# A change to a kernel

A Trainium2 kernel in Tile for eight cores. Each change is traced through the code before it is run; then its result is given, and at the end why.

## The inputs

From the reference program:

~~~python
kernel_name = 'mk_vit_tower_d1_tok_img256_r4_34f72c'
~~~

The reference program's inputs, by name, type and shape, before any split over the cores:

~~~text
x: bfloat16 [16, 1, 128, 512]
L0_tok_W: bfloat16 [64, 64]
L0_tok_b: bfloat16 [64]
L0_tok_pos_embed: bfloat16 [1, 1024, 64]
L0_attn_Wk: bfloat16 [64, 64]
L0_attn_bk: bfloat16 [64]
L0_attn_Wq: bfloat16 [64, 64]
L0_attn_bq: bfloat16 [64]
L0_attn_Wv: bfloat16 [64, 64]
L0_attn_bv: bfloat16 [64]
L0_attn_Wr: bfloat16 [64, 64]
L0_attn_br: bfloat16 [64]
L0_ffn_gate_w: bfloat16 [64, 16]
L0_ffn_gate_b: bfloat16 [16]
L0_ffn_w1: bfloat16 [16, 64, 128]
L0_ffn_w2: bfloat16 [16, 64, 128]
L0_ffn_w3: bfloat16 [16, 128, 64]
~~~

## The kernel

This version passes the check below.

~~~python
from concourse import mybir, bass
from concourse.libnrt import PhysicalAddress
from concourse.replica_groups import get_dma_mask_from_physical, logical_to_physical_core_id
BF = mybir.dt.bfloat16
F32 = mybir.dt.float32
ALU = mybir.AluOpType
ACT = mybir.ActivationFunctionType
AX = mybir.AxisListType
EPS = 1e-5
def input_shard_spec():
    return {"x": (("core_a", "core_b", "hbm"), None, None, None)}
def kernel(tc, ins, outs):
    nc = tc.nc
    out = outs[0]
    from contextlib import ExitStack
    with ExitStack() as st:
        cp = st.enter_context(tc.tile_pool(name="const", bufs=1))
        wp = st.enter_context(tc.tile_pool(name="work", bufs=1))
        rp = st.enter_context(tc.tile_pool(name="rot", bufs=3))
        hp = st.enter_context(tc.tile_pool(name="hps", bufs=1, space=bass.MemoryType.PSUM))
        ps = st.enter_context(tc.tile_pool(name="ps", bufs=6, space=bass.MemoryType.PSUM))
        ET = mybir.EngineType
        st.enter_context(tc.manual_schedule(engines={ET.PE, ET.DVE, ET.Activation, ET.Pool}))
        def bank(dt=F32):
            return ps.tile([128, 512 if dt == F32 else 1024], dt, tag="b", name="b")
        X = cp.tile([128, 8, 128], BF, name="X")
        xs = ins["x"].rearrange("i o (m r) (q f) -> (i o m) q r f", r=8, q=4)
        wst = cp.tile([64, 5, 64], BF, name="wst")
        bqr = cp.tile([1, 64], BF, name="bqr")
        bqb = cp.tile([128, 1], BF, name="bqb")
        bvc = cp.tile([65, 1], BF, name="bvc")
        wrb = cp.tile([65, 64], BF, name="wrb")
        pos = cp.tile([65, 1024], BF, name="pos")
        gw = cp.tile([128, 16], BF, name="gw")
        gb = cp.tile([1, 16], BF, name="gb")
        w1 = cp.tile([128, 16, 128], BF, name="w1")
        w2 = cp.tile([128, 16, 128], BF, name="w2")
        w3 = cp.tile([128, 16, 64], BF, name="w3")
        for q, eng in enumerate((nc.gpsimd, nc.sync, nc.scalar, nc.sync)):
            eng.dma_start(out=X[q:128:4, :, :], in_=xs[:, q, :, :])
        nc.scalar.dma_start(out=wst[:, 0, :], in_=ins["L0_tok_W"][:, :])
        nc.scalar.dma_start(out=pos[0:64, :], in_=ins["L0_tok_pos_embed"].rearrange("o (c j) e -> (o c) (j e)", j=16))
        nc.scalar.preload_act_table_set("natural_log_exp_and_others")
        nc.sync.dma_start(out=pos[64:65, :].rearrange("o (j e) -> o j e", e=64),
                          in_=ins["L0_tok_b"][None, None, :].to_broadcast([1, 16, 64]))
        nc.sync.dma_start(out=wst[:, 1, :], in_=ins["L0_attn_Wk"][:, :])
        nc.sync.dma_start(out=wst[:, 2, :], in_=ins["L0_attn_Wq"][:, :])
        nc.sync.dma_start(out=wst[:, 3, :], in_=ins["L0_attn_Wv"][:, :])
        nc.sync.dma_start(out=wst[:, 4, :], in_=ins["L0_attn_Wr"][:, :])
        nc.sync.dma_start(out=bqr[:], in_=ins["L0_attn_bq"][None, :])
        nc.sync.dma_start(out=bqb[0:64, :], in_=ins["L0_attn_bq"][:, None])
        nc.sync.dma_start(out=bqb[64:128, :], in_=ins["L0_attn_bq"][:, None])
        nc.sync.dma_start(out=bvc[0:64, :], in_=ins["L0_attn_bv"][:, None])
        nc.sync.dma_start(out=wrb[64:65, :], in_=ins["L0_attn_br"][None, :])
        nc.sync.dma_start(out=gb[:], in_=ins["L0_ffn_gate_b"][None, :])
        nc.sync.dma_start(out=gw[0:64, :], in_=ins["L0_ffn_gate_w"][:, :])
        nc.sync.dma_start(out=gw[64:128, :], in_=ins["L0_ffn_gate_w"][:, :])
        for t, n in ((w1, "L0_ffn_w1"), (w2, "L0_ffn_w2")):
            sw = ins[n].rearrange("e d h -> d e h")
            nc.sync.dma_start(out=t[0:64], in_=sw)
            nc.sync.dma_start(out=t[64:128], in_=sw)
        nc.sync.dma_start(out=w3[:], in_=ins["L0_ffn_w3"].rearrange("e h o -> h e o"))
        ones = cp.tile([128, 128], BF, name="ones")
        nc.vector.memset(ones[:], 1.0)
        idf = cp.tile([128, 128], F32, name="idf")
        nc.vector.memset(idf[:], 1.0)
        epst = cp.tile([128, 1], F32, name="epst")
        nc.vector.memset(epst[:], EPS)
        nc.vector.memset(bvc[64:65, :], 1.0)
        mask = cp.tile([128, 16, 8], BF, name="mask")
        nc.vector.memset(mask[:], 1.0)
        sel = cp.tile([128, 8, 128], BF, name="sel")
        nc.vector.memset(sel[:], 1.0)
        id2 = cp.tile([65, 2, 64], BF, name="id2")
        nc.vector.memset(id2[64:65], 1.0)
        bd = cp.tile([128, 4, 128], BF, name="bd")
        nc.vector.memset(bd[:], 0.0)
        selT = cp.tile([128, 1152], BF, name="selT")
        nc.vector.memset(selT[:], 0.0)
        gwf = cp.tile([128, 2, 16], F32, name="gwf")
        nc.vector.memset(gwf[:], 0.0)
        M = cp.tile([128, 128], BF, name="M")
        nc.vector.memset(M[:], 0.0)
        idh = cp.tile([128, 128], BF, name="idh")
        every = [cp.tile([128, 8, 256 if p else 512], BF, name=f"every{p}") for p in range(4)]
        rows = [slice(0, 128), slice(0, 128), slice(0, 64), slice(64, 128)]
        nc.gpsimd.affine_select(out=idf[:], in_=idf[:], compare_op=ALU.is_equal, fill=0.0, base=0,
                                pattern=[[-1, 128]], channel_multiplier=1)
        idb = cp.tile([128, 128], BF, name="idb")
        nc.vector.tensor_copy(idb[:], idf[:])
        nc.vector.tensor_scalar(idh[:], idf[:], 0.5, None, op0=ALU.mult)
        nc.vector.tensor_copy(id2[0:64], idb[0:64, 0:64][:, None, :].to_broadcast([64, 2, 64]))
        wst2 = cp.tile([64, 5, 2, 64], BF, name="wst2")
        nc.gpsimd.affine_select(out=mask[:], in_=mask[:], compare_op=ALU.is_ge, fill=0.0, base=0,
                                pattern=[[-8, 16], [0, 8]], channel_multiplier=1)
        nc.gpsimd.affine_select(out=mask[:], in_=mask[:], compare_op=ALU.is_ge, fill=0.0, base=7,
                                pattern=[[8, 16], [0, 8]], channel_multiplier=-1)
        nc.gpsimd.affine_select(out=sel[:], in_=sel[:], compare_op=ALU.is_ge, fill=0.0, base=7,
                                pattern=[[-128, 8], [-1, 128]], channel_multiplier=8)
        nc.gpsimd.affine_select(out=sel[:], in_=sel[:], compare_op=ALU.is_ge, fill=0.0, base=0,
                                pattern=[[128, 8], [1, 128]], channel_multiplier=-8)
        nc.gpsimd.tensor_copy(selT[:].rearrange("p (c x) -> p c x", x=144)[:, :, 0:16],
                              mask[:, :, 0][:, None, :].to_broadcast([128, 8, 16]))
        nc.gpsimd.tensor_copy(wst2[:, 1:5], wst[:, 1:5, None, :].to_broadcast([64, 4, 2, 64]))
        bqc = cp.tile([128, 1], F32, name="bqc")
        wrT = cp.tile([128, 64], BF, name="wrT")
        nc.vector.tensor_copy(wst2[:, 0:1], wst[:, 0:1, None, :].to_broadcast([64, 1, 2, 64]))
        maskf = mask[:].rearrange("p a b -> p (a b)")
        def warm(n):
            t = bank()
            for _ in range(n):
                nc.tensor.matmul(t[:], ones[:], ones[:][:, None, :].to_broadcast([128, 4, 128]), start=True, stop=True)
        def prep(lo, hi):
            wps = bank(BF)
            for i in range(lo, hi):
                nc.tensor.transpose(wps[:, i * 64:(i + 1) * 64],
                                    wst2[:, i, :, :].rearrange("p a b -> p (a b)"), idb[0:64, 0:64])
            wv = wps[:, 0:320].rearrange("p (i o) -> p i o", o=64)
            m = min(hi, 4)
            eng = nc.vector.tensor_copy if lo == 0 else nc.scalar.copy
            eng(bd[0:64, lo:m, 0:64], wv[0:64, lo:m, :])
            eng(bd[64:128, lo:m, 64:128], wv[64:128, lo:m, :])
            return wv
        warm(9)
        XT = wp.tile([128, 8, 128], BF, name="XT")
        Xr = wp.tile([128, 16, 8, 8], BF, name="Xr")
        xv = X[:].rearrange("p r (j c) -> p j r c", c=8)
        for i in range(2):
            nc.vector.tensor_copy(Xr[:, 8 * i:8 * i + 8], xv[:, 8 * i:8 * i + 8])
        prep(0, 1)
        h = [bank() for i in range(2)]
        xps = [bank(BF) for i in range(2)]
        for j2 in range(8):
            nc.tensor.transpose(xps[j2 // 4][:, (j2 % 4) * 128:(j2 % 4 + 1) * 128],
                                Xr[:, 2 * j2:2 * j2 + 2].rearrange("p j r c -> p (j r c)"), idb[:])
        for i in range(2):
            nc.vector.tensor_copy(XT[:, 4 * i:4 * i + 4, :].rearrange("p a b -> p (a b)"), xps[i][:, 0:512])
        for i in range(2):
            for j2 in range(4):
                nc.tensor.matmul(h[i][:, j2 * 128:(j2 + 1) * 128], XT[:, 4 * i + j2, :], bd[:, 0, :],
                                 start=(j2 == 0), stop=False, skip_group_check=True)
            nc.tensor.matmul(h[i][:], id2[:].rearrange("p a b -> p (a b)"), pos[:, i * 512:(i + 1) * 512],
                             start=False, stop=True, skip_group_check=True)
        class Norm:
            def load(self, src):
                self.src = src
                self.hc = rp.tile([128, 8, 64], F32, name="hc")
                nc.scalar.copy(self.hc[:], src)
            def squares(self):
                self.sq = rp.tile([128, 8, 64], F32, name="sq")
                nc.scalar.activation(self.sq[:], self.src, ACT.Square)
            def sums(self):
                self.s = rp.tile([128, 8], F32, name="s")
                nc.vector.tensor_reduce(self.s[:], self.hc[:], AX.X, ALU.add)
            def mean(self):
                self.m = rp.tile([128, 8], F32, name="m")
                nc.vector.tensor_scalar(self.m[:], self.s[:], 1.0 / 64, None, op0=ALU.mult)
                self.m2 = rp.tile([128, 8], F32, name="m2")
                nc.vector.scalar_tensor_tensor(self.m2[:], self.s[:], 1.0 / 4096, self.s[:], ALU.mult, ALU.mult)
            def center(self, xc):
                self.xc = xc
                nc.gpsimd.tensor_tensor(xc, self.hc[:], self.m[:][:, :, None].to_broadcast([128, 8, 64]), ALU.subtract)
            def square(self):
                self.ss = rp.tile([128, 8], F32, name="ss")
                nc.vector.tensor_reduce(self.ss[:], self.sq[:], AX.X, ALU.add)
            def var(self):
                v = rp.tile([128, 8], F32, name="v")
                nc.vector.scalar_tensor_tensor(v[:], self.ss[:], 1.0 / 64, self.m2[:], ALU.mult, ALU.subtract)
                lnv = rp.tile([128, 8], F32, name="lnv")
                nc.scalar.activation(lnv[:], v[:], ACT.Ln, bias=epst[:])
                self.r = rp.tile([128, 8], F32, name="r")
                nc.scalar.activation(self.r[:], lnv[:], ACT.Exp, scale=-0.5)
            def scale(self, dst, eng=None):
                (eng or nc.vector).tensor_tensor(dst, self.xc, self.r[:][:, :, None].to_broadcast([128, 8, 64]), ALU.mult)
        warm(3)
        xc = wp.tile([128, 16, 64], F32, name="xc")
        xnb = wp.tile([128, 16, 64], BF, name="xnb")
        ln = [Norm(), Norm()]
        for i in range(2):
            ln[i].load(h[i][:].rearrange("p (j e) -> p j e", e=64))
            ln[i].squares()
        h2 = [hp.tile([128, 2, 4, 64], F32, name=f"h2_{i}") for i in range(2)]
        for i in range(2):
            for a in range(2):
                nc.tensor.matmul(h2[i][64 * a:64 * a + 64], id2[:, 0, :],
                                 pos[:, None, (8 * a + 4 * i) * 64:(8 * a + 4 * i + 4) * 64].to_broadcast([65, 2, 256]),
                                 start=True, stop=False, skip_group_check=True)
            for jp in range(2):
                for img in range(2):
                    for a in range(2):
                        nc.tensor.matmul(h2[i][64 * a:64 * a + 64, img, 2 * jp:2 * jp + 2, :],
                                         XT[:, 4 * a + 2 * i + jp, 64 * img:64 * img + 64], bd[:, 0, :],
                                         start=False, stop=False, skip_group_check=True)
        wv = prep(1, 5)
        warm(7)
        ln[0].sums()
        ln[0].mean()
        ln[0].center(xc[:, 0:8, :])
        ln[0].square()
        ln[1].sums()
        ln[0].var()
        ln[1].mean()
        ln[1].center(xc[:, 8:16, :])
        ln[1].square()
        ln[1].var()
        for i in range(2):
            ln[i].scale(xnb[:, 8 * i:8 * i + 8, :])
        nc.scalar.copy(wrT[:], wv[:, 4, :])
        nc.scalar.copy(wrb[0:64, :], wv[0:64, 4, :])
        xnbf = xnb[:].rearrange("p j e -> p (j e)")
        xn = wp.tile([128, 16, 64], F32, name="xn")
        xlo = wp.tile([128, 16, 64], BF, name="xlo")
        for i in range(2):
            hs = slice(8 * i, 8 * i + 8)
            ln[i].scale(xn[:, hs, :], nc.gpsimd)
            nc.gpsimd.tensor_tensor(xlo[:, hs, :], xn[:, hs, :], xnb[:, hs, :], ALU.subtract)
            if i == 0:
                nc.gpsimd.tensor_copy(bqc[:], bqb[:])
        nc.gpsimd.tensor_copy(gwf[0:64, 0, :], gw[0:64, :])
        nc.gpsimd.tensor_copy(gwf[64:128, 1, :], gw[64:128, :])
        for p in range(4):
            nc.gpsimd.memset(every[p][rows[p], 1:8, :].bitcast(F32), 0.0)
        cc = st.enter_context(tc.collective(replica_groups=[list(range(8))], shared_outs=[e[r] for e, r in zip(every, rows)], sems=4))
        nqm = wp.tile([128, 8, 16], BF, name="nqm")
        kmx = wp.tile([128, 2], F32, name="kmx")
        vT = wp.tile([128, 8, 128], BF, name="vT")
        qps, kps, vps = [bank(), bank()], [], []
        for i in range(2):
            nc.tensor.matmul(qps[i][:], ones[0:1, :], bqr[:, None, :].to_broadcast([1, 8, 64]),
                             start=True, stop=False, skip_group_check=True)
        for i in range(2):
            qp = qps[i]
            for c in range(4):
                s0 = (4 * i + c) * 128
                nc.tensor.matmul(qp[:, c * 128:(c + 1) * 128], xnbf[:, s0:s0 + 128], bd[:, 2, :],
                                 start=False, stop=True, skip_group_check=True)
            nc.vector.tensor_reduce(nqm[:, 4 * i:4 * i + 4, :],
                                    qp[:].rearrange("p (c g k) -> p c g k", g=16, k=8), AX.X, ALU.max, negate=True)
            kp = bank()
            nc.tensor.matmul(kp[:], bd[:, 1, :], xnbf[:, i * 512:(i + 1) * 512], start=True, stop=True)
            kps.append(kp)
        def values(i):
            vp = bank()
            for c in range(4):
                s0 = (4 * i + c) * 128
                nc.tensor.matmul(vp[:, c * 128:(c + 1) * 128], xnbf[:, s0:s0 + 128], bd[:, 3, :],
                                 start=(c == 0), stop=True, skip_group_check=True)
            vps.append(vp)
        values(0)
        values(1)
        nqps = bank(BF)
        nc.tensor.transpose(nqps[:, 0:128], nqm[:].rearrange("p c g -> p (c g)"), idb[:])
        nqT = wp.tile([128, 128], BF, name="nqT")
        nc.scalar.copy(nqT[:], nqps[:, 0:128])
        for i in range(2):
            nc.vector.tensor_reduce(kmx[:, i:i + 1], kps[i][:], AX.X, ALU.max)
        nkm = wp.tile([128, 1], F32, name="nkm")
        nc.vector.tensor_reduce(nkm[:], kmx[:], AX.X, ALU.max, negate=True)
        eQ = wp.tile([128, 1024], BF, name="eQ")
        Qn = wp.tile([128, 1024], BF, name="Qn")
        for i in range(2):
            qp = bank()
            nc.tensor.matmul(qp[:], bd[:, 2, :], xnbf[:, i * 512:(i + 1) * 512], start=True, stop=False,
                             skip_group_check=True)
            for c in range(4):
                nc.tensor.matmul(qp[:, c * 128:(c + 1) * 128], sel[:, 4 * i + c, :], nqT[:],
                                 start=False, stop=True, skip_group_check=True)
            nc.scalar.activation(eQ[:, i * 512:(i + 1) * 512], qp[:], ACT.Exp, bias=bqc[:])
        for i in range(2):
            nc.vector.tensor_copy(vT[:, 4 * i:4 * i + 4, :].rearrange("p a b -> p (a b)"), vps[i][:])
        def addT(lhs, rhs, i):
            lv = lhs.rearrange("c (p j) -> c p j", j=16)
            for j4 in range(4):
                for a in range(2):
                    nc.tensor.matmul(h2[i][64 * a:64 * a + 64, :, j4, :], lv[:, :, 8 * a + 4 * i + j4], rhs,
                                     start=False, stop=False, skip_group_check=True)
        def bias(i):
            nc.tensor.matmul(h2[i][:], bvc[:].to_broadcast([65, 128]),
                             wrb[:, None, :].to_broadcast([65, 8, 64]), start=False, stop=False, skip_group_check=True)
        xlof = xlo[:].rearrange("p j e -> p (j e)")
        for i in range(2):
            addT(xnbf, idb[:], i)
        sps = bank()
        for c in range(8):
            nc.tensor.matmul(sps[:, 0:128], selT[:, c * 128:(c + 1) * 128], eQ[:, c * 128:(c + 1) * 128],
                             start=(c == 0), stop=(c == 7))
        eKo = wp.tile([128, 1024], BF, name="eKo")
        eK = wp.tile([128, 8, 128], BF, name="eK")
        ks = wp.tile([128, 2], F32, name="ks")
        kst = wp.tile([128, 1], F32, name="kst")
        rk = wp.tile([128, 1], F32, name="rk")
        ekp = [bank(BF), bank(BF)]
        for i in range(2):
            nc.scalar.activation(eKo[:, i * 512:(i + 1) * 512], kps[i][:], ACT.Exp, bias=nkm[:], accum_out=ks[:, i:i + 1])
        lq = wp.tile([128, 128], F32, name="lq")
        rq = wp.tile([128, 128], BF, name="rq")
        nc.scalar.activation(lq[:], sps[:, 0:128], ACT.Ln)
        nc.scalar.activation(rq[:], lq[:], ACT.Exp, scale=-1.0)
        for i in range(2):
            for c in range(4):
                s0 = (4 * i + c) * 128
                nc.tensor.transpose(ekp[i][:, c * 128:(c + 1) * 128], eKo[:, s0:s0 + 128], idb[:])
            nc.vector.tensor_copy(eK[:, 4 * i:4 * i + 4, :].rearrange("p a b -> p (a b)"), ekp[i][:, 0:512])
            if i == 0:
                bias(0)
                bias(1)
        nc.vector.tensor_tensor(kst[:], ks[:, 0:1], ks[:, 1:2], ALU.add)
        qbs = []
        for i in range(2):
            qb = bank()
            qbs.append(qb)
            for c in range(4):
                nc.tensor.matmul(qb[:, c * 128:(c + 1) * 128], sel[:, 4 * i + c, :], rq[:],
                                 start=(c == 0), stop=True, skip_group_check=True)
        def normQ(i):
            nc.vector.tensor_tensor(Qn[:, i * 512:(i + 1) * 512], eQ[:, i * 512:(i + 1) * 512], qbs[i][:], ALU.mult)
        cps = bank()
        for c in range(8):
            nc.tensor.matmul(cps[:, 0:128], vT[:, c, :], eK[:, c, :], start=(c == 0), stop=(c == 7))
        normQ(0)
        addT(xlof, idb[:], 0)
        cT = wp.tile([128, 128], BF, name="cT")
        nc.vector.tensor_tensor(cT[:], cps[:, 0:128], maskf, ALU.mult)
        nc.vector.reciprocal(rk[:], kst[:])
        normQ(1)
        mps = bank()
        nc.tensor.matmul(mps[:, 0:64], cT[:], wrT[:], start=True, stop=True)
        addT(xlof, idb[:], 1)
        for img in range(2):
            r = slice(64 * img, 64 * img + 64)
            nc.scalar.activation(M[r, r], mps[r, 0:64], ACT.Copy, scale=rk[r])
        gps = bank()
        nc.tensor.matmul(gps[:, 0:16], ones[0:64, :], gw[0:64, :], start=True, stop=True, skip_group_check=True)
        nc.tensor.matmul(gps[:, 16:32], ones[0:1, :], gb[:], start=False, stop=True, skip_group_check=True)
        Gb = cp.tile([128, 2, 1, 16], F32, name="Gb")
        nc.vector.tensor_copy(Gb[:].rearrange("p a o e -> p (a o e)"), gps[:, 0:32])
        for i in range(2):
            addT(Qn[:], M[:], i)
        h = h2
        own = [None] + [cp.tile([128, 256], BF, name=f"own{p}") for p in range(1, 4)]
        o = [own[p][rows[p]] if p else every[0][:, 0, :] for p in range(4)]
        ov = out.rearrange("(r m) (c a i j) e -> a i m c r (j e)", m=2, a=2, i=2, j=4)
        def core0(arm):
            phys = logical_to_physical_core_id(arm.logical - arm.logical % 8, arm.node_id_4)
            return PhysicalAddress.from_phys(phys, node_id=arm.node_id_4)
        def finished(p):
            cols = slice(0, 8) if p == 0 else slice(0, 4) if p == 1 else slice(4, 8)
            nc.scalar.copy(o[p], hv2[p > 0][rows[p], cols, :].rearrange("p j e -> p (j e)"))
        def gather(p):
            r = rows[p]
            if p:
                for a in range(r.start // 64, r.stop // 64):
                    (nc.scalar if p > 1 else nc.sync).dma_start(out=ov[a, 1, min(p - 1, 1), :, 0], in_=own[p][64 * a:64 * a + 64])
            for arm in tc.SwitchCoreId([ET.Pool], n=512):
                rank, to = arm.logical % 8, core0(arm)
                if rank:
                    cc.remote_dma(every[p][r, rank, :], o[p], remote_sem=cc.sems[p], pid=to.pnc, routing_id=to.rid,
                                  dma_engine_mask=get_dma_mask_from_physical(arm.pa.phys, to.phys))
                else:
                    cc.wait_entry_barrier(synchronizes=[every[p][r]])
                    inc = 0
                    for q in range(1, 8):
                        phys = logical_to_physical_core_id(arm.logical + q, arm.node_id_4)
                        inc += bin(get_dma_mask_from_physical(phys, to.phys)).count("1")
                    cc.wait_inc(cc.sems[p], inc, acquire=[every[p][r]])
            for a in range(r.start // 64, r.stop // 64):
                if p:
                    eng = nc.scalar if p == 3 else nc.sync
                    eng.dma_start(out=ov[a, 1, min(p - 1, 1), :, 1:8], in_=every[p][64 * a:64 * a + 64, 1:8, :])
                else:
                    for m in range(2):
                        nc.sync.dma_start(out=ov[a, 0, m, :, :],
                                          in_=every[0][64 * a:64 * a + 64, :, m * 256:(m + 1) * 256])
        dp = st.enter_context(tc.tile_pool(name="dram", bufs=1, space=bass.MemoryType.DRAM))
        NPE = 6
        xTf, xTb, dbc, x2, gates, lps = [], [], [], [], [], []
        for i in range(2):
            xTf.append(wp.tile([128, 512], F32, name=f"xTf{i}"))
            xTb.append(wp.tile([128, 512], BF, name=f"xTb{i}"))
            dbc.append(wp.tile([128, 16, 512], BF, name=f"dbc{i}"))
            x2.append(wp.tile([128, 8, 64], BF, name=f"x2_{i}"))
            gates.append(wp.tile([128, 8, 16], BF, name=f"gates{i}"))
        ths, ges, Ls, mG, pbs = {}, {}, {}, {}, {}
        def raw(i):
            tp = bank()
            hf = n2[i].hc[:].rearrange("p j e -> p (j e)")
            for j2 in range(4):
                nc.tensor.transpose(tp[:, j2 * 128:(j2 + 1) * 128], hf[:, j2 * 128:(j2 + 1) * 128], idf[:])
            nc.scalar.copy(xTf[i][:], tp[:])
        def turn(i):
            tp = bank(BF)
            x2f = x2[i][:].rearrange("p j e -> p (j e)")
            for j2 in range(4):
                nc.tensor.transpose(tp[:, j2 * 128:(j2 + 1) * 128], x2f[:, j2 * 128:(j2 + 1) * 128], idb[:])
            return lambda: nc.scalar.copy(xTb[i][:], tp[:, 0:512])
        def logits(i):
            lps.append(bank())
            for j2 in range(4):
                nc.tensor.matmul(lps[i][:, j2 * 32:(j2 + 1) * 32], xTf[i][:, j2 * 128:(j2 + 1) * 128],
                                 gwf[:].rearrange("p a b -> p (a b)"), start=(j2 == 0), stop=True, skip_group_check=True)
        def offset(i):
            mG[i] = rp.tile([128, 8, 16], F32, name="mG")
            nc.gpsimd.tensor_tensor(mG[i][:], n2[i].m[:][:, :, None].to_broadcast([128, 8, 16]),
                                    Gb[:, 0].to_broadcast([128, 8, 16]), ALU.mult)
        def normed(i, part):
            if part == 0:
                Ls[i] = rp.tile([128, 8, 16], F32, name="Ls")
                nc.vector.tensor_tensor(Ls[i][:], lps[i][:, 0:128].rearrange("p (j e) -> p j e", e=16), mG[i][:],
                                        ALU.subtract)
            elif part == 1:
                nc.vector.tensor_tensor(Ls[i][:], Ls[i][:], n2[i].r[:][:, :, None].to_broadcast([128, 8, 16]), ALU.mult)
            else:
                nc.vector.tensor_tensor(Ls[i][:], Ls[i][:], Gb[:, 1].to_broadcast([128, 8, 16]), ALU.add)
        mxs, tss = {}, {}
        def top(i):
            mxs[i] = mx = rp.tile([128, 8, 8], F32, name="mx")
            for j in range(8):
                nc.vector.max(mx[:, j, :], Ls[i][:, j, :])
        def gating_a(i, fill=()):
            fill = list(fill) + [lambda: None] * 3
            Lv, mx = Ls[i][:], mxs[i]
            sm = rp.tile([128, 8], F32, name="sm")
            nc.vector.tensor_tensor(sm[:], mx[:, :, 0], mx[:, :, 1], ALU.add)
            fill[0]()
            tss[i] = t = rp.tile([128, 8, 16], F32, name="t")
            nc.vector.scalar_tensor_tensor(t[:], sm[:][:, :, None].to_broadcast([128, 8, 16]), -0.5, Lv,
                                           ALU.mult, ALU.add)
            fill[1]()
        def chosen(i):
            ges[i] = ge = rp.tile([128, 8, 16], F32, name="ge")
            nc.vector.tensor_tensor(ge[:], Ls[i][:], mxs[i][:, :, 1:2].to_broadcast([128, 8, 16]), ALU.is_ge)
        def tanh(i):
            ths[i] = th = rp.tile([128, 8, 16], F32, name="th")
            nc.scalar.activation(th[:], tss[i][:], ACT.Tanh)
        def gating_b(i):
            nc.vector.scalar_tensor_tensor(gates[i][:], ths[i][:], 1.0, ges[i][:], ALU.add, ALU.mult)
        def gating_c(i):
            dps = bank()
            nc.tensor.matmul(dps[:, 0:128], gates[i][:].rearrange("p j e -> p (j e)"), idh[:], start=True, stop=True)
            dT = rp.tile([128, 128], BF, name="dT")
            nc.vector.tensor_copy(dT[:], dps[:, 0:128])
            dd = dp.tile([2, 16, 4, 128], BF, name=f"dd{i}")
            nc.sync.dma_start(out=dd[:].rearrange("b e a c -> a b e c"), in_=dT[:])
            for lo, hi in ((0, 4), (4, 8), (8, 16)) if i else ((NPE, 8), (8, 12), (12, 16)):
                for par in range(2):
                    src = dd[par, lo:hi].rearrange("e a c -> (e a c)")[None, :].to_broadcast([64, (hi - lo) * 512])
                    nc.sync.dma_start(out=dbc[i][64 * par:64 * par + 64, lo:hi, :].rearrange("p e f -> p (e f)"), in_=src)
        def spread(i, e):
            pb = bank()
            for j in range(8):
                par = j % 2
                nc.tensor.matmul(pb[64 * par:64 * par + 64, (j // 2) * 128:(j // 2 + 1) * 128],
                                 gates[i][:, j, e:e + 1].to_broadcast([128, 64]), idh[:],
                                 start=True, stop=True, skip_group_check=True)
            if e < 2:
                pbs[e] = pb
            else:
                nc.scalar.copy(dbc[i][:, e, :], pb[:])
        n2 = [Norm(), Norm()]
        hv2 = [h[i][:].rearrange("p a j e -> p (a j) e") for i in range(2)]
        xc2 = wp.tile([128, 16, 64], F32, name="xc2")
        n2[0].load(hv2[0])
        n2[0].squares()
        raw(0)
        n2[1].load(hv2[1])
        n2[1].squares()
        warm(2)
        n2[0].sums()
        n2[0].mean()
        n2[0].center(xc2[:, 0:8, :])
        n2[0].square()
        offset(0)
        n2[0].var()
        n2[1].sums()
        n2[1].mean()
        logits(0)
        raw(1)
        n2[0].scale(x2[0][:], nc.gpsimd)
        offset(1)
        n2[1].center(xc2[:, 8:16, :])
        warm(3)
        normed(0, 0)
        n2[1].square()
        normed(0, 1)
        n2[1].var()
        normed(0, 2)
        nc.scalar.preload_act_table_set("silu_and_others")
        logits(1)
        copy0 = turn(0)
        top(0)
        normed(1, 0)
        gating_a(0, [lambda: normed(1, 1)])
        tanh(0)
        chosen(0)
        normed(1, 2)
        copy0()
        gating_b(0)
        n2[1].scale(x2[1][:], nc.gpsimd)
        warm(4)
        NL = 6
        steps = [(i, ((e, slice(0, 4), slice(0, 2)),)) for i in range(2) for e in range(16 - NL * i)]
        steps += [(1, tuple((e + d, slice(0, 2), slice(0, 2)) for d in range(2))) for e in range(16 - NL, 16, 2)]
        rest = [(e, slice(2, 4), slice(a, a + 1)) for a in range(2) for e in range(16 - NL, 16)]
        steps += [(1, tuple(rest[u:u + 4])) for u in range(0, 2 * NL, 4)]
        lasts = {len(steps) - 1 - d: p for d, p in ((3, 1), (1, 2), (0, 3))}
        n = len(steps)
        av, bv, sv, hv, xdv = {}, {}, {}, {}, {}
        def project(k, w, src):
            i, parts = steps[k]
            b = [bank(), bank()]
            for par in range(2):
                r = slice(64 * par, 64 * par + 64)
                to = 0
                for e, js, aa in parts:
                    x = src(i, e)[r].rearrange("p (j a c) -> p j a c", a=2, c=64)[:, js, aa, :]
                    w_ = 64 * (js.stop - js.start) * (aa.stop - aa.start)
                    x = x.rearrange("p j a c -> p j (a c)") if w_ > 128 else x[:, :, 0, :]
                    nc.tensor.matmul(b[par][:, to:to + w_], w[r, e, :], x, start=(to == 0),
                                     stop=True, skip_group_check=True)
                    to += w_
            return b
        def first(k):
            av[k] = project(k, w1, lambda i, e: xTb[i])
        def gated(k):
            if k in bv:
                return
            i, parts = steps[k]
            for e, js, aa in parts:
                if (i, e) in xdv:
                    continue
                if i == 0 and e < 2:
                    xdv[i, e] = xds[e]
                else:
                    xdv[i, e] = xd = rp.tile([128, 512], BF, name="xd", bufs=8)
                    nc.gpsimd.tensor_tensor(xd[:], xTb[i][:], dbc[i][:, e, :], ALU.mult)
            bv[k] = project(k, w2, lambda i, e: xdv[i, e])
        def silu(k):
            if k in sv or k == n:
                return
            sv[k] = []
            for par in range(2):
                s1 = rp.tile([128, 512], BF, name="s1", bufs=6)
                nc.scalar.activation(s1[:], av[k][par][:], ACT.Silu)
                sv[k].append(s1)
        def hidden(k):
            hv[k] = []
            for par in range(2):
                hd = rp.tile([128, 512], BF, name="hd", bufs=6)
                hb = bv[k][par]
                if (2 * k + par) % 6 == 5:
                    hb = rp.tile([128, 512], BF, name="hb", bufs=2)
                    nc.scalar.copy(hb[:], bv[k][par][:])
                nc.vector.tensor_tensor(hd[:], hb[:], sv[k][par][:], ALU.mult)
                hv[k].append(hd)
        def second(k):
            i, parts = steps[k]
            for par in range(2):
                to = 0
                for e, js, aa in parts:
                    for j2 in range(js.start, js.stop):
                        w_ = 64 * (aa.stop - aa.start)
                        nc.tensor.matmul(hv2[i][64 * aa.start:64 * aa.stop, 2 * j2 + par, :], hv[k][par][:, to:to + w_],
                                         w3[:, e, :], start=False, stop=(e == 15), skip_group_check=True)
                        to += w_
            if k in lasts:
                finished(lasts[k])
                gather(lasts[k])
        xds = []
        gating_c(0)
        spread(0, 0)
        spread(0, 2)
        spread(0, 1)
        for e in range(2):
            xd = rp.tile([128, 512], BF, name=f"xd{e}", bufs=1)
            nc.vector.tensor_tensor(xd[:], xTb[0][:], pbs[e][:], ALU.mult)
            xds.append(xd)
        first(0)
        silu(0)
        top(1)
        spread(0, 3)
        gated(0)
        first(1)
        hidden(0)
        gated(1)
        silu(1)
        gating_a(1)
        spread(0, 4)
        hidden(1)
        first(2)
        second(0)
        gated(2)
        silu(2)
        tanh(1)
        chosen(1)
        spread(0, 5)
        hidden(2)
        first(3)
        second(1)
        for k in range(3, n):
            gated(k)
            if k + 1 < n:
                first(k + 1)
            silu(k)
            hidden(k)
            if k - 1 in lasts:
                silu(k + 1)
            if k - 2 in lasts and k + 1 < n:
                gated(k + 1)
            second(k - 1)
            if k == 3:
                gating_b(1)
            elif k == 4:
                gating_c(1)
            elif k == 6:
                copy1 = turn(1)
            elif k == 7:
                copy1()
            elif k == 18:
                finished(0)
            elif k == 23:
                gather(0)
        second(n - 1)
~~~

## The check

Each version is built for the chip and then run in the instruction-level simulator with its race detector on. The run must end, and the outputs must be finite and agree with the reference within bounds. A version can fail by a data race, a semaphore race, a deadlock, NaN or inf, wrong values, a read of memory that it has not written, or a refusal by the build. The simulator fills memory that was never written with NaN and refuses most reads of bytes that still belong to an earlier tile. Tile gives a tile its slot at its first write; tiles of one tag take their slots in the order in which the code first writes them, while other ready work may be reordered; a deadlock over slots is found when the kernel is built.

## Change 1, to the kernel above

~~~diff
--- before.py
+++ after.py
@@ -381,6 +381,12 @@
             x2.append(wp.tile([128, 8, 64], BF, name=f"x2_{i}"))
             gates.append(wp.tile([128, 8, 16], BF, name=f"gates{i}"))
         ths, ges, Ls, mG, pbs = {}, {}, {}, {}, {}
+        held, turns = {}, {"a": 0, "b": 0}
+        def slot(tag):
+            if not held:
+                held.update({t: [bank() for _ in range(3)] for t in "ab"})
+            turns[tag] += 1
+            return held[tag][turns[tag] % 3][:]
         def raw(i):
             tp = bank()
             hf = n2[i].hc[:].rearrange("p j e -> p (j e)")
@@ -388,7 +394,7 @@
                 nc.tensor.transpose(tp[:, j2 * 128:(j2 + 1) * 128], hf[:, j2 * 128:(j2 + 1) * 128], idf[:])
             nc.scalar.copy(xTf[i][:], tp[:])
         def turn(i):
-            tp = bank(BF)
+            tp = slot("b").bitcast(BF) if i else bank(BF)[:]
             x2f = x2[i][:].rearrange("p j e -> p (j e)")
             for j2 in range(4):
                 nc.tensor.transpose(tp[:, j2 * 128:(j2 + 1) * 128], x2f[:, j2 * 128:(j2 + 1) * 128], idb[:])
@@ -435,7 +441,7 @@
         def gating_b(i):
             nc.vector.scalar_tensor_tensor(gates[i][:], ths[i][:], 1.0, ges[i][:], ALU.add, ALU.mult)
         def gating_c(i):
-            dps = bank()
+            dps = slot("b")
             nc.tensor.matmul(dps[:, 0:128], gates[i][:].rearrange("p j e -> p (j e)"), idh[:], start=True, stop=True)
             dT = rp.tile([128, 128], BF, name="dT")
             nc.vector.tensor_copy(dT[:], dps[:, 0:128])
@@ -446,7 +452,7 @@
                     src = dd[par, lo:hi].rearrange("e a c -> (e a c)")[None, :].to_broadcast([64, (hi - lo) * 512])
                     nc.sync.dma_start(out=dbc[i][64 * par:64 * par + 64, lo:hi, :].rearrange("p e f -> p (e f)"), in_=src)
         def spread(i, e):
-            pb = bank()
+            pb = slot("a" if e in (2, 3, 5) else "b")
             for j in range(8):
                 par = j % 2
                 nc.tensor.matmul(pb[64 * par:64 * par + 64, (j // 2) * 128:(j // 2 + 1) * 128],
@@ -455,7 +461,7 @@
             if e < 2:
                 pbs[e] = pb
             else:
-                nc.scalar.copy(dbc[i][:, e, :], pb[:])
+                nc.scalar.copy(dbc[i][:, e, :], pb)
         n2 = [Norm(), Norm()]
         hv2 = [h[i][:].rearrange("p a j e -> p (a j) e") for i in range(2)]
         xc2 = wp.tile([128, 16, 64], F32, name="xc2")
@@ -505,9 +511,9 @@
         lasts = {len(steps) - 1 - d: p for d, p in ((3, 1), (1, 2), (0, 3))}
         n = len(steps)
         av, bv, sv, hv, xdv = {}, {}, {}, {}, {}
-        def project(k, w, src):
+        def project(k, w, src, tag):
             i, parts = steps[k]
-            b = [bank(), bank()]
+            b = [slot(tag), slot(tag)]
             for par in range(2):
                 r = slice(64 * par, 64 * par + 64)
                 to = 0
@@ -520,7 +526,7 @@
                     to += w_
             return b
         def first(k):
-            av[k] = project(k, w1, lambda i, e: xTb[i])
+            av[k] = project(k, w1, lambda i, e: xTb[i], "a")
         def gated(k):
             if k in bv:
                 return
@@ -533,14 +539,14 @@
                 else:
                     xdv[i, e] = xd = rp.tile([128, 512], BF, name="xd", bufs=8)
                     nc.gpsimd.tensor_tensor(xd[:], xTb[i][:], dbc[i][:, e, :], ALU.mult)
-            bv[k] = project(k, w2, lambda i, e: xdv[i, e])
+            bv[k] = project(k, w2, lambda i, e: xdv[i, e], "b")
         def silu(k):
             if k in sv or k == n:
                 return
             sv[k] = []
             for par in range(2):
                 s1 = rp.tile([128, 512], BF, name="s1", bufs=6)
-                nc.scalar.activation(s1[:], av[k][par][:], ACT.Silu)
+                nc.scalar.activation(s1[:], av[k][par], ACT.Silu)
                 sv[k].append(s1)
         def hidden(k):
             hv[k] = []
@@ -549,8 +555,9 @@
                 hb = bv[k][par]
                 if (2 * k + par) % 6 == 5:
                     hb = rp.tile([128, 512], BF, name="hb", bufs=2)
-                    nc.scalar.copy(hb[:], bv[k][par][:])
-                nc.vector.tensor_tensor(hd[:], hb[:], sv[k][par][:], ALU.mult)
+                    nc.scalar.copy(hb[:], bv[k][par])
+                    hb = hb[:]
+                nc.vector.tensor_tensor(hd[:], hb, sv[k][par][:], ALU.mult)
                 hv[k].append(hd)
         def second(k):
             i, parts = steps[k]
@@ -572,7 +579,7 @@
         spread(0, 1)
         for e in range(2):
             xd = rp.tile([128, 512], BF, name=f"xd{e}", bufs=1)
-            nc.vector.tensor_tensor(xd[:], xTb[0][:], pbs[e][:], ALU.mult)
+            nc.vector.tensor_tensor(xd[:], xTb[0][:], pbs[e], ALU.mult)
             xds.append(xd)
         first(0)
         silu(0)
~~~

### Trace

1. The hunks, in the diff's order.
- `slot(tag)`, `held` and `turns`: at its first call six `bank()` tiles are made, three under "a" and three under "b". Each call steps a counter and returns an AP of `held[tag][turns[tag] % 3]`.
- `turn`: for i = 1 it takes a "b" slot bitcast to BF; for i = 0 it still takes `bank(BF)[:]`.
- `gating_c`: `dps` becomes a "b" slot.
- `spread`: "a" for e in 2, 3, 5, otherwise "b". The copy and `pbs` now use APs.
- `project` takes a tag and two slots; `first` uses "a", `gated` uses "b".
- `silu`, `hidden` and the `xd` loop drop `[:]` because the operands are already APs.

2. Is there room for six tiles held to the end? The pool `ps` has `bufs=6` under tag "b", and `hp` holds the two banks `h2_0` and `h2_1`: 8 of the 8 banks that the Trainium skill gives per partition. The question is whether a later `bank()` call could wait for ever. The first `slot` call is in `gating_c(0)`. `raw`, `logits`, `turn(0)` and every `warm` are called before it. After it come `gating_c`, `spread`, `project` and `turn(1)`, all on `slot`. No further `bank()` call remains.

3. Can the six tiles get their slots? Each is placed at its first write, in code order b[1], b[2], a[1], b[0], a[2], a[0]. The earlier tenants have had their readers in the code by then: `lps[1]` in `normed(1, 0)`, the `turn(0)` tile in `copy0()`, `raw` tiles in their own copies. Nothing here needs a later instruction in order to proceed.

4. Are the new operands legal? `held[...][:]` is a [128, 512] F32 AP, and `.bitcast(BF)` gives [128, 1024] BF, of which the transposes use 0:512 columns. `bitcast` on an AP already appears at `every[p][rows[p], 1:8, :].bitcast(F32)`. In `hidden`, `hb` is either a PSUM AP or `hb[:]` after the copy, so `tensor_tensor(hd[:], hb, sv...)` takes an AP both ways, with at most one PSUM input. Readers are VectorE and ScalarE; GpSimd gets none of them. These close.

5. The meaning of the rotation changes, though. Before, each `bank()` was a new tile, which could not take a slot until the earlier tile's readers had finished. Now two trips share one tile, so a second write in program order is just a later write to the same bytes. Dependencies make it wait only for readers that precede it in the code. A reader placed after it gets the new data. So for every slot the read must come before the next reuse in code order. The counters are run by hand below.

6. Prologue, "b" counter: `gating_c(0)` b1, read at once into `dT`. `spread(0,0)` b2, `spread(0,1)` b0, both read by the `xd` loop. `gated(0)` turns 4 and 5: b1, b2. `hidden(0)` reads them, then `gated(1)` turns 6 and 7: b0, b1. `spread(0,4)` turn 8: b2, while b0 and b1 are still unread; no overlap. `hidden(1)` reads, then `gated(2)` turns 9 and 10: b0, b1, read by `hidden(2)`. Loop k = 3: `gated(3)` turns 11 and 12: b2, b0, read by `hidden(3)` in the same trip before `gated(4)`. "b" holds up here.

7. Prologue, "a" counter: `spread(0,2)` turn 1: a1, copied. `first(0)` turns 2 and 3: a2, a0, read by `silu(0)`. `spread(0,3)` turn 4: a1, copied. `first(1)` turns 5 and 6: a2, a0, after `silu(0)`. `silu(1)` reads. `first(2)` turns 7 and 8: a1, a2. `silu(2)` reads. `spread(0,5)` turn 9: a0, copied. `first(3)` turns 10 and 11: `av[3]` = a1, a2. At this point `silu(3)` has not been called.

8. Loop, k = 3. The code is `gated(k)`, then `first(k + 1)`, then `silu(k)`. `first(4)` takes turns 12 and 13: 12 % 3 = 0 and 13 % 3 = 1, so `av[4]` = a0, a1. But a1 is `av[3][0]`, still unread. Is there an earlier `silu(3)`? The prologue calls `silu(0)`, `silu(1)`, `silu(2)` only, and `if k - 1 in lasts` cannot hold this early. So `first(4)` par 1 writes a1 with `start=(to == 0)`, which clears the bits and overwrites all 512 columns. Then `silu(3)` par 0 reads `av[3][0]`, that is, step 4's odd-half projection.

9. Middle trip, k = 10: `first(k)` takes turns t and t+1, `first(k+1)` takes t+2 and t+3, and t+3 equals t modulo 3. So par 0 is lost in every such trip. The steps number 16 + 10 + 3 + 3 = 32, and `lasts` is {28: 1, 30: 2, 31: 3}. At k = 29, `silu(30)` is called early, so step 30 escapes; step 31 has no later `first`. Steps 3 to 29 all multiply the wrong `s1` for par 0.

10. How does it show? Could it be a race? The overwriting matmul waits for the earlier reader of a1 (`silu(2)`), and `silu(3)` waits for the newest write to a1, so every pair of accesses is ordered. Could it be a read of foreign bytes? The tile is the same live one, and all 512 columns were written. A deadlock? `first(4)` waits only on code that precedes it. NaN? The bytes are ordinary finite projections.

11. The remaining place: `turn(1)` at the end of trip 6 takes one "b" slot, `gated(7)` takes the other two, and `copy1()` comes before `gated(8)`. That holds. `gating_c(1)` at k = 4 uses its slot at once, after `hidden(4)`.

12. Weighing: one certain fault on every schedule. With three "a" slots and two steps' pairs live at once, `silu(k)` par 0 reads step k+1's par 1 for 27 of the 32 steps. The gated FFN sum is then built from the wrong activations for half of the tokens, far beyond rounding. The forecast is finite but wrong outputs.

Verdict before the run: it gives wrong values (chance of passing: 3 in 100).

### Result

The version failed with a data race.

~~~text
concourse.bass_interp.WorkerRaceCondition: Worker process crashed during simulation: 1 (exit code 1), 2 (exit code 1), 3 (exit code 1), 4 (exit code 1), 5 (exit code 1), 6 (exit code 1), 7 (exit code 1), 8 (exit code 1)
Worker 1 raised bass_rust.PsumBankConflict: PSUM bank conflict (core 0): PE WRITE(b_633) and the earlier PE WRITE(b_633) both use PSUM bank 5, partitions 0-31, and nothing orders them: the earlier instruction is PE instruction #538 and engine PE is only synchronized with PE instructions through #536. PSUM collision: two Tensor Engine matmuls from different row tiles (stationary operands at SBUF partitions 0 and 64, tiling mode 64x128) write the same PSUM bank quadrant (partitions 0-127 and 0-127) without ordering. The PE array runs different row tiles of one tiling mode concurrently; on trn2 t [cut]
Prior Instruction I-770 :  PE Matmult wait:S[Activation_88]>=41 out=[dt.float32@b_633_set:[[512, 128], [1, 512]]] in=[dt.bfloat16@xTb0_511_set:[[512, 64], [1, 512]], dt.bfloat16@w1_120_set+384:[[2048, 64], [1, 128]]] start_tensor_calc=True stop_tensor_calc=True tile_size=(64, 128) tile_position=(0, 0) ldweights=False  layer=timed_kernel
Current Instruction I-785 :  PE Matmult out=[dt.float32@b_633_set:[[512, 128], [1, 512]]] in=[dt.bfloat16@xTb0_511_set+32768:[[512, 64], [1, 512]], dt.bfloat16@w1_120_set+131584:[[2048, 64], [1, 128]]] start_tensor_calc=True stop_tensor_calc=True tile_size=(64, 128) tile_position=(64, 0) ldweights=False  update:S[PE_88]+=2 layer=timed_kernel
Prior Instruction Traceback:
File "kernel.py", line 604, in kernel
first(3)
File "kernel.py", line 529, in first
av[k] = project(k, w1, lambda i, e: xTb[i], "a")
File "kernel.py", line 524, in project
nc.tensor.matmul(b[par][:, to:to + w_], w[r, e, :], x, start=(to == 0),
C
~~~

## Trying a fix

Step 8 finds the reuse, but step 10 wrongly calls every pair of accesses ordered. Both writes to `b_633` follow `silu(2)`, and nothing between them orders one after the other. The prior write, I-770, is `first(3)` par 0: `w1` offset 384 is e = 3, at row tile (0, 0). The current write, I-785, has offset 131584 = 64 * 2048 + 4 * 128, so it is `first(4)` par 1, at (64, 0). Queue order does not order different row tiles of one tiling mode. The `slot(tag)` line in `project` set this off. While both writes use the same slot, a repair must put a read between them. Calling `silu(k)` before `first(k + 1)` does so on every trip. Giving "a" four tiles would leave "b" two, and `spread(0, 4)` would then overwrite an unread half of `bv[1]`.

~~~diff
--- before.py
+++ after.py
@@ -606,7 +606,7 @@
         for k in range(3, n):
             gated(k)
+            silu(k)
             if k + 1 < n:
                 first(k + 1)
-            silu(k)
             hidden(k)
             if k - 1 in lasts:
~~~

`first(k + 1)` par 1 now waits for `silu(k)` par 0, which waited for the earlier matmul, so the row tiles are ordered and the values right. The prologue counts and "b" already read before each reuse; the early `silu(30)` also precedes `first(31)`. ScalarE's own order is unchanged and every wait points back in the code, so no deadlock should arise. The remaining risk is the bitcast slot of `turn(1)`, whose use the failed run need not have reached. Chance of passing: 90 in 100.

The patched version passed the check.

The run confirms the patch; the patched version was not run on a chip. It cures the fault: the read now stands between the two writes, so their order and the value are both mended. "does so on every trip" is too wide: in trip 30 `silu(30)` returns at once, its read made in trip 29. Given up is `first(k + 1)` par 1 running ahead of `silu(k)` par 0. The three and three split stays.

## Why change 1 failed

The rule is in the Trainium skill's PSUM page and in the message: different row tiles may not write one bank at the same time, and software must order them. In the kernel before the change, each `bank()` that `first(k)` took was a new tile, whose slot came free only after `silu(k)` had read it.

On a chip the failing version would be harmed: even if the two matmuls never overlap, `silu(3)` par 0 would read step 4's par 1 by the code's own order.

The trace in hindsight. Steps 8 and 9 found the right slot, trip and overwrite; the recount of turns, of the 32 steps and of the 27 affected ones agrees. Step 10 tested the new write against the old reader `silu(2)`, and `silu(3)` against the newest write, but never the two writes against each other.

The printed `r = slice(64 * par, 64 * par + 64)` gives par 0 and par 1 different row tiles, and step 8 itself had par 1 writing what par 0 wrote. With the PSUM page's rule on row tiles, that decides for a race. Step 12 repeats the error by ranking only the wrong values. Those are real by the code, but the failing run stopped before any comparison. The patched version does not have them, because each read comes before the reuse.

To carry over. When fresh PSUM tiles are replaced by a hand rotation, check each reuse for a reader in code order between the two writes. Where there is none, a second write that overwrites loses the data of the first. If, besides, the two matmuls have stationary operands at different row tiles of one tiling mode, write the same bank quadrant and nothing else orders them, the write pair is itself a race.
